# Finer-grained overlap in the expert phase: the gather semaphore split in two, list matmuls threaded one at a time, x waits per half, and the first low parts of w1 moved into the threshold search

A Trainium2 kernel in raw Bass, reviewed for correctness before it was run.

## The reference

~~~python
import numpy as np
import jax
import jax.numpy as jnp
def _softmax(x, axis=-1):
    return jax.nn.softmax(x, axis=axis)
def _gelu(x):
    return jax.nn.gelu(x, approximate=True)
def _silu(x):
    return jax.nn.silu(x)
def _sigmoid(x):
    return jax.nn.sigmoid(x)
def _layernorm(x, axis=-1, eps=1e-05):
    m = jnp.mean(x, axis=axis, keepdims=True)
    v = jnp.var(x, axis=axis, keepdims=True)
    return (x - m) / jnp.sqrt(v + eps)
def _scatter_add(tgt, idx, src, axis=0):
    return tgt.at[idx].add(src)
def _segment_sum(src, seg, n):
    return jax.ops.segment_sum(src, seg, n)
kernel_name = 'mk_xattn_ffn_d1_seqx_r4_6b9e56'
def setup_inputs(seed: int=0):
    np.random.seed(seed)
    _w = jnp.asarray
    def _rec_inputs():
        import jax
        import jax.numpy as jnp
        _rk = jax.random.key(seed)
        x = 7.22e-05 + 1 * jax.random.normal(jax.random.fold_in(_rk, 1), (4, 1024, 256), jnp.float32)
        _lenS = 1024 - jax.random.randint(jax.random.fold_in(_rk, 7), (4,), 0, max(1, 1024 // 4) + 1, jnp.int32)
        _lenS2 = 154 - jax.random.randint(jax.random.fold_in(_rk, 8), (4,), 0, max(1, 154 // 4) + 1, jnp.int32)
        _ctx_1024P = jax.random.normal(jax.random.fold_in(_rk, 11), (4, 16, 256), jnp.float32)
        _ctx_1024c = jax.random.dirichlet(jax.random.fold_in(_rk, 511), 0.3 * jnp.ones((16,), jnp.float32), (4, 154))
        _ctx_1024t = jnp.einsum('bsk,bkd->bsd', _ctx_1024c, _ctx_1024P)
        _ctx_1024t = _ctx_1024t * jax.lax.rsqrt(jnp.mean(jnp.square(_ctx_1024t)) + 1e-12) * 0.953939
        ctx_1024 = 4.13588e-05 + 0.999923 * (_ctx_1024t + 0.3 * jax.random.normal(jax.random.fold_in(_rk, 611), (4, 154, 256), jnp.float32))
        return (x, ctx_1024)
    x, ctx_1024 = _rec_inputs()
    def _L0_xattn_setup():
        import jax, jax.numpy as jnp
        import numpy as np
        B, L1, L2 = (4, 512, 512)
        INP1_DIM = INP2_DIM = 256
        QK_DIM = V_DIM = 256
        HEAD_N = 16
        QK_HEAD = QK_DIM // HEAD_N
        V_HEAD = V_DIM // HEAD_N
        SCALE = 1.0 / QK_HEAD ** 0.5
        def _linear_params(key, out_dim, in_dim):
            kw, kb = jax.random.split(key)
            bound = 1.0 / np.sqrt(in_dim)
            W = jax.random.uniform(kw, (out_dim, in_dim), jnp.float32, -bound, bound)
            b = jax.random.uniform(kb, (out_dim,), jnp.float32, -bound, bound)
            return (W, b)
        key = jax.random.key(seed)
        k1, k2, kq, kk, kv = jax.random.split(key, 5)
        inp1 = jax.random.normal(k1, (B, L1, INP1_DIM), jnp.float32)
        inp2 = jax.random.normal(k2, (B, L2, INP2_DIM), jnp.float32)
        Wq, bq = _linear_params(kq, QK_DIM, INP1_DIM)
        Wk, bk = _linear_params(kk, QK_DIM, INP2_DIM)
        Wv, bv = _linear_params(kv, V_DIM, INP2_DIM)
        return {'inp1': inp1, 'inp2': inp2, 'Wq': Wq, 'bq': bq, 'Wk': Wk, 'bk': bk, 'Wv': Wv, 'bv': bv, 'rescale_with_score': 1}
    _L0_xattn_all = _L0_xattn_setup()
    _L0_xattn_in = {k: v for k, v in _L0_xattn_all.items() if k in ('Wq', 'bq', 'Wk', 'bk', 'Wv', 'bv')}
    del _L0_xattn_all
    def _L0_ffn_setup():
        import jax, jax.numpy as jnp
        import numpy as np
        from math import ceil
        CAPACITY_FACTOR = 2.0
        MIN_CAPACITY = 4
        key = jax.random.key(seed)
        ks = jax.random.split(key, 4)
        B, S, D, Di, E = (4, 512, 256, 1024, 8)
        x = jax.random.normal(ks[0], (B, S, D), dtype=jnp.float32)
        Wr = jax.random.normal(ks[1], (D, E), dtype=jnp.float32) * D ** (-0.5)
        W1 = jax.random.normal(ks[2], (E, D, Di), dtype=jnp.float32) * D ** (-0.5)
        b1 = jnp.zeros((E, Di), dtype=jnp.float32)
        W2 = jax.random.normal(ks[3], (E, Di, D), dtype=jnp.float32) * Di ** (-0.5)
        b2 = jnp.zeros((E, D), dtype=jnp.float32)
        return {'x': x, 'Wr': Wr, 'W1': W1, 'b1': b1, 'W2': W2, 'b2': b2}
    _L0_ffn_all = _L0_ffn_setup()
    _L0_ffn_in = {k: v for k, v in _L0_ffn_all.items() if k in ('Wr', 'W1', 'b1', 'W2', 'b2')}
    del _L0_ffn_all
    return {'x': x, 'ctx_1024': ctx_1024, 'L0_xattn_Wq': _L0_xattn_in['Wq'], 'L0_xattn_bq': _L0_xattn_in['bq'], 'L0_xattn_Wk': _L0_xattn_in['Wk'], 'L0_xattn_bk': _L0_xattn_in['bk'], 'L0_xattn_Wv': _L0_xattn_in['Wv'], 'L0_xattn_bv': _L0_xattn_in['bv'], 'L0_ffn_Wr': _L0_ffn_in['Wr'], 'L0_ffn_W1': _L0_ffn_in['W1'], 'L0_ffn_b1': _L0_ffn_in['b1'], 'L0_ffn_W2': _L0_ffn_in['W2'], 'L0_ffn_b2': _L0_ffn_in['b2']}
def reference(x, ctx_1024, L0_xattn_Wq, L0_xattn_bq, L0_xattn_Wk, L0_xattn_bk, L0_xattn_Wv, L0_xattn_bv, L0_ffn_Wr, L0_ffn_W1, L0_ffn_b1, L0_ffn_W2, L0_ffn_b2):
    import jax
    import jax.numpy as jnp
    def _L0_xattn_ref(inp1, inp2, Wq, bq, Wk, bk, Wv, bv, rescale_with_score):
        import jax, jax.numpy as jnp
        import numpy as np
        B, L1, L2 = (4, 512, 512)
        INP1_DIM = INP2_DIM = 256
        QK_DIM = V_DIM = 256
        HEAD_N = 16
        QK_HEAD = QK_DIM // HEAD_N
        V_HEAD = V_DIM // HEAD_N
        SCALE = 1.0 / QK_HEAD ** 0.5
        def _linear_params(key, out_dim, in_dim):
            kw, kb = jax.random.split(key)
            bound = 1.0 / np.sqrt(in_dim)
            W = jax.random.uniform(kw, (out_dim, in_dim), jnp.float32, -bound, bound)
            b = jax.random.uniform(kb, (out_dim,), jnp.float32, -bound, bound)
            return (W, b)
        b, l1, _ = inp1.shape
        l2 = inp2.shape[1]
        q = (jnp.einsum('bld,ed->ble', inp1, Wq) + bq).reshape(b, l1, HEAD_N, QK_HEAD)
        k = (jnp.einsum('bmd,ed->bme', inp2, Wk) + bk).reshape(b, l2, HEAD_N, QK_HEAD)
        v = (jnp.einsum('bmd,ed->bme', inp2, Wv) + bv).reshape(b, l2, HEAD_N, V_HEAD)
        s = jax.nn.softmax(jnp.einsum('blhd,bmhd->blmh', q, k) * SCALE, axis=2)
        res = jnp.einsum('blmh,bmhd->blhd', s, v)
        if rescale_with_score:
            denom = jnp.sqrt(jnp.sum(s * s, axis=2))[..., None]
            res = res / denom
        return res.reshape(b, l1, -1)
    def _L0_ffn_ref(x, Wr, W1, b1, W2, b2):
        import jax, jax.numpy as jnp
        import numpy as np
        from math import ceil
        CAPACITY_FACTOR = 2.0
        MIN_CAPACITY = 4
        B, S, D = x.shape
        E = Wr.shape[1]
        N = B * S
        k = max(MIN_CAPACITY, ceil(N * CAPACITY_FACTOR / E))
        xt = x.reshape(N, D)
        scores = jax.nn.softmax(xt @ Wr, axis=-1)
        G, idx = jax.lax.top_k(scores.T, k)
        X_in = xt[idx]
        h = jax.nn.gelu(jnp.einsum('ekd,edh->ekh', X_in, W1) + b1[:, None, :], approximate=False)
        X_e = jnp.einsum('ekh,ehd->ekd', h, W2) + b2[:, None, :]
        contrib = (G[..., None] * X_e).reshape(E * k, D)
        out = jnp.zeros((N, D), dtype=x.dtype).at[idx.reshape(-1)].add(contrib)
        return out.reshape(B, S, D)
    x = x + _L0_xattn_ref(_layernorm(x, axis=-1), ctx_1024, L0_xattn_Wq, L0_xattn_bq, L0_xattn_Wk, L0_xattn_bk, L0_xattn_Wv, L0_xattn_bv, 1)
    x = x + _L0_ffn_ref(_layernorm(x, axis=-1), L0_ffn_Wr, L0_ffn_W1, L0_ffn_b1, L0_ffn_W2, L0_ffn_b2)
    return x
_drawn_inputs = setup_inputs
def setup_inputs(seed=0):
    import zlib
    import numpy as np
    out = dict(_drawn_inputs(seed))
    spreads = {'L0_ffn_b1': (0.0, 0.8), 'L0_ffn_b2': (0.0, 0.649)}
    factors = {'L0_xattn_bq': 6.439, 'L0_xattn_bk': 8.0}
    for name, (base, spread) in spreads.items():
        noise = np.random.default_rng([zlib.crc32(name.encode()), seed]).standard_normal(out[name].shape)
        drawn = base * np.exp(spread * noise) if base else spread * noise
        out[name] = jnp.asarray(drawn.astype(out[name].dtype))
    for name, factor in factors.items():
        out[name] = (out[name] * factor).astype(out[name].dtype)
    return out
~~~

## The kernel before

This version passed the check below.

Parts that the change does not touch are left out, as marked.

~~~python
import numpy as np
import concourse.bass as bass
from concourse import mybir
from contextlib import ExitStack
B, L1, L2, D = 4, 1024, 154, 256
H, DH = 16, 16
NE, DI, CAP = 8, 1024, 1024
P = 128
N = B * L1
CT = 512
TPC = CT // P
NCH = N // CT
NT = N // P
KD = D // P
REM = L2 - P
HPT = P // DH
NPAIR = H // 2
NQUAD = H // 4
MT = DI // P
ST = CAP // P
EPS = 1e-5
SCALE = 1.0 / DH ** 0.5
RSQRT_SEED = 0x5F3759DF
FIRST_LOADS = 11
EXPERT_STEPS = 19
PIECES = 8
HOTS = 4
PRIMED = {"logits_ready": 1, "x2T_ready": 1, "x2n_stored": 16}
DVE_STEPS = 38
ROUNDS = 8
SHIFTS = [26, 22, 18, 14, 10, 6, 2, 0]
MAX_GROUPS = [(0, 3), (3, 3), (6, 2)]
C_IDENT, C_ONES, C_BLOCK = 0, 128, 256
C_HALF = 384
C_HEAD = C_HALF + 2
C_ESC = C_HEAD + HPT
C_FIRST = C_ESC + 1
C_SUM = C_FIRST + NE
C_VR = C_SUM + 32
C_ALL = C_VR + H * 32
B_TRI, B_ONES, B_IOTA, B_TOK = 0, 128, 256, 384
B_IOTA8 = B_TOK + NT * 2
B_ALL = B_IOTA8 + ST
# ... lines 44 to 78 left out
class Tally:
# ... lines 80 to 92 left out
    def next(self, sem, k=1):
        self.wait(sem, self.add(sem, k))
    def loop(self, first, end, body):
        before = dict(self.n)
        with self.engine.Fori(0, end - first) as trip:
# ... lines 98 to 104 left out
def build_kernel(nc, x_d, ctx_d, wq_d, wk_d, wv_d, bq_d, bk_d, bv_d, wr_d, w1_d, b1_d, w2_d, b2_d,
# ... lines 106 to 108 left out
    ALU, ACT, AX = mybir.AluOpType, mybir.ActivationFunctionType, mybir.AxisListType.X
    ctx = ExitStack()
    with ctx:
        def sb(name, shape, dt, stack=ctx):
            return stack.enter_context(nc.sbuf_tensor(name, shape, dt))
        sems = {}
        def sem(name):
            sems[name] = ctx.enter_context(nc.semaphore(name))
            return sems[name]
        x2n_rows = nc.dram_tensor("x2n_rows", [N, D], f32, kind="Internal").ap()
# ... lines 119 to 218 left out
        bank = [ctx.enter_context(nc.psum_tensor(f"bank{i}", [P, 512], f32)) for i in range(8)]
        MAXB, SCB, OB, MISC = bank[0:2], bank[2:5], bank[5], bank[6:8]
        HIDB = [bank[i] for i in (0, 1, 2, 5)]
        YB, TURNB, LISTB = bank[3:5], bank[5:7], bank[7]
# ... lines 223 to 284 left out
        gates_split = sem("gates_split")
        w1_in = sem("w1_in")
        w2_in = sem("w2_in")
        b2_in = sem("b2_in")
        w1hi_ready = sem("w1hi_ready")
        w1lo_ready = sem("w1lo_ready")
        w2hi_ready = sem("w2hi_ready")
        w2lo_ready = sem("w2lo_ready")
        b1c_ready = sem("b1c_ready")
        hot_ready = sem("hot_ready")
        hot_hi_ready = sem("hot_hi_ready")
        values_ready = sem("values_ready")
        list_full = sem("list_full")
        list_ready = sem("list_ready")
        gathered = sem("gathered")
        x_turned = sem("x_turned")
        xhi_ready = sem("xhi_ready")
        xlo_ready = sem("xlo_ready")
        hidden_full = sem("hidden_full")
        gelu_done = sem("gelu_done")
        hid_ready = sem("hid_ready")
        y_full = sem("y_full")
        y_taken = sem("y_taken")
        y_ready = sem("y_ready")
# ... lines 309 to 315 left out
            q_stacked: 2 * 16 * 12, max_full: 48, max_free: 48, negmax_ready: 2,
            negmaxT_ready: 2, m_stacked: 32, score_full: 48, exp_done: 48, sq_done: 32,
            av_done: 8, o_copied: 8, ot_ready: 8, rs_ready: 2, res_ready: 2, x1_ready: 2,
            ln2_stats: 2, ln2_rstd: 2, x2n_ready: 2, x2T_ready: 4, x1_stored: 32,
            x2n_stored: 32, dve_step: DVE_STEPS, pool_step: 4,
        }.items()} | {"quads": 2 * NQUAD}
        per_expert = {s.name: k for s, k in {
            w1_in: 16, w2_in: 16, b2_in: 16, w1hi_ready: PIECES, w1lo_ready: PIECES,
            w2hi_ready: PIECES, w2lo_ready: PIECES, b1c_ready: 1, hot_ready: HOTS,
            hot_hi_ready: 1, values_ready: 1, list_full: 1, list_ready: 1, gathered: 16 * ST, x_turned: 4,
            xhi_ready: 4, xlo_ready: 4, hidden_full: 2 * MT, gelu_done: 2 * MT,
            hid_ready: 2 * MT, y_full: ST, y_taken: ST, y_ready: ST, scattered: 16 * ST,
            carried: 1 + ST, dve_step: EXPERT_STEPS,
        }.items()}
        def every_expert(tally, expert):
            tally.per_batch = per_expert
            expert(0, True)
            tally.loop(1, NE - 1, lambda e: expert(e, True))
            expert(NE - 1, False)
# ... lines 335 to 351 left out
        TILES = [(i, part) for i in range(2) for part in range(3)]
        block = ctx.enter_context(nc.Block())
        @block.sync
        def _(sp):
# ... lines 356 to 443 left out
            def load_w1(e):
                sp.dma_start(w1raw[:, :].rearrange("p (k n) -> p k n", k=KD),
                             w1_d[e].rearrange("(k p) n -> p k n", p=P)).then_inc(w1_in, 16)
            def load_w2(e):
                sp.dma_start(w2raw[:, :].rearrange("p (m n) -> p m n", m=MT),
# ... lines 449 to 466 left out
        def _(act):
# ... lines 468 to 478 left out
            def project_values():
                filled = take(1)
                tally.wait(v_ready, tally.add(v_staged) - 1)
                act.activation(vst[:, :, :], filled[:, :].rearrange("p (a e) -> p a e", a=2),
                               ACT.Copy).then_inc(v_staged, 1)
            def norm_turned():
                for d in range(KD):
                    act.activation(xnT[:, d, :], take(d)[:, :], ACT.Copy).then_inc(xnT_ready, 1)
            def queries():
                tally.wait(q_stacked, tally.n.get("q_stacked", 0))
# ... lines 489 to 492 left out
            def maxima():
                filled = take(1)
                tally.wait(m_stacked, tally.n.get("m_stacked", 0))
                act.activation(negmaxT[:, :], filled[0:32, :], ACT.Copy).then_inc(negmaxT_ready, 1)
                tally.add(m_stacked, 16)
            def exponential(quad, n):
# ... lines 499 to 505 left out
            def outputs(quad, parity):
                tally.next(av_done)
                act.activation(osb[:, parity, quad, :], OB[:, :], ACT.Copy).then_inc(o_copied, 1)
            def outputs_turned(t):
                filled = take(t % 2)
                if t == 0:
                    tally.wait(res_ready, tally.add(res_ready) - 1)
                act.activation(ot[:, t * H:(t + 1) * H, :],
                               filled[:, :].rearrange("p (h r) -> p h r", r=32)[:, :, 0:DH + 1],
                               ACT.Copy).then_inc(ot_ready, 1)
            def route_turned():
                for d in range(KD):
                    act.activation(x2T[:, d, :], take(d)[:, :], ACT.Copy).then_inc(x2T_ready, 1)
            def router_logits(g):
                act.activation(logits[:, bass.ds(g * TPC, TPC), :],
                               take(0)[:, 0:TPC * NE].rearrange("p (t e) -> p t e", e=NE),
                               ACT.Copy).then_inc(logits_ready, 1)
            act.wait_ge(ks_const_in, 16)
            act.activation(ks[96:128, :, :].rearrange("p a c -> p (a c)"),
                           sq[96:128, 0:6, :].rearrange("p a c -> p (a c)"), ACT.Copy)\
               .then_inc(ks_const, 1)
            act.wait_ge(first_in, 16 * FIRST_LOADS)
            third = B_ALL // 3
            for i, s in enumerate((logits_ready, x2T_ready, x2n_stored)):
                act.activation(cb[:, i * third:(i + 1) * third], osb[:, 0, 0, i * third:(i + 1) * third],
                               ACT.Copy).then_inc(s, PRIMED[s.name])
            project_keys()
            project_values()
# ... lines 534 to 536 left out
            def chunk(b, g, parity, has):
                for slot in range(3 * NQUAD):
                    quad, r = slot // 3, slot % 3
                    if r == 0 and (quad >= 2 or has["finish"]):
                        outputs((quad + 2) % NQUAD, parity if quad >= 2 else 1 - parity)
                    for n in (2 * r, 2 * r + 1):
                        exponential(quad, n)
                    if has["prepare"]:
# ... lines 545 to 548 left out
                        if slot == 9:
                            maxima()
                    if has["route"] and slot == 3:
                        route_turned()
                    if has["finish"] and 4 <= slot < 4 + TPC:
                        outputs_turned(slot - 4)
                    if has["route"] and slot == 8:
                        router_logits(g - 2)
                    if parity == 0 and has["load"]:
                        if slot == 10:
                            project_keys()
                        if slot == 11:
                            project_values()
            every_chunk(tally, chunk)
            outputs(NQUAD - 2, 1)
            outputs(NQUAD - 1, 1)
            for t in range(TPC):
                outputs_turned(t)
            for g in (NCH - 2, NCH - 1):
                route_turned()
                router_logits(g)
            attention_over(act)
            act.wait_ge(maxima_taken, 1)
            act.activation(exps[:, :, :], scores[:, :, :], ACT.Exp).then_inc(exps_ready, 1)
            act.wait_ge(scores_ready, 1)
            for k in range(1, NCH, 2):
                act.activation(copies[:, k * TPC:(k + 1) * TPC, :]
                               .rearrange("p t (e j) -> p t e j", e=NE),
                               scores[:, :, k * TPC:(k + 1) * TPC].rearrange("p e (t a) -> p t e a", a=1)
                               .broadcast_to([P, TPC, NE, P // NE]), ACT.Copy).then_inc(copies_ready, 1)
            for k in range(1, NCH, 2):
                act.wait_ge(copies_turned, k + 1)
                act.activation(scoresT[:, k * CT:(k + 1) * CT], bank[k][:, :], ACT.Copy)\
                   .then_inc(scoresT_ready, 1)
            def split_w1():
                tally.next(w1_in, 16)
                n = KD * DI // PIECES
                for i in range(PIECES):
                    act.activation(w1s[0][:, i * n:(i + 1) * n], w1raw[:, i * n:(i + 1) * n],
                                   ACT.Copy).then_inc(w1hi_ready, 1)
            def split_w2(i):
                if i == 0:
                    tally.next(w2_in, 16)
                n = MT * D // PIECES
                act.activation(w2s[0][:, i * n:(i + 1) * n], w2raw[:, i * n:(i + 1) * n],
                               ACT.Copy).then_inc(w2hi_ready, 1)
            def split_x(g):
                h, d = g // KD, g % KD
                tally.next(x_turned)
                act.activation(xt[0][:, d, h * CT:(h + 1) * CT], TURNB[g % 2][:, :], ACT.Copy)\
                   .then_inc(xhi_ready, 1)
            def expert(e, has_next):
                for k in range(2 * MT):
                    tally.next(hidden_full)
                    if k == 0:
                        tally.next(b1c_ready)
                    tally.wait(hid_ready, tally.add(hid_ready) - 4)
                    act.activation(hact[:, k % 4, :], HIDB[k % 4][:, :], ACT.Gelu,
                                   bias=b1c[:, k % MT:k % MT + 1]).then_inc(gelu_done, 1)
                    if 3 <= k < 3 + PIECES:
                        split_w2(k - 3)
                if has_next:
                    split_w1()
                    for g in range(4):
                        split_x(g)
            split_w1()
            for g in range(4):
                split_x(g)
            every_expert(tally, expert)
        @block.tensor
        def _(pe):
            tally = Tally(pe, per_batch)
            def so_far(*events):
                for s in events:
                    tally.wait(s, tally.n.get(s.name, 0))
            def project_keys():
                tally.next(ctx_in, 16)
                so_far(ot_ready, klo_ready, logits_ready)
                for et in range(KD):
                    for d in range(KD):
# ... lines 629 to 634 left out
            def project_values():
                so_far(v_staged, negmaxT_ready)
                for part, (a, b) in enumerate(((0, P), (L2, L2 + P))):
                    for d in range(KD):
# ... lines 639 to 642 left out
            def turn(src, ready, k_ready, free):
                tally.next(ready)
                so_far(*free)
                for d in range(KD):
                    for t in range(TPC):
# ... lines 648 to 654 left out
            def queries():
                so_far(xnT_ready)
                for et in range(KD):
                    for d in range(KD):
# ... lines 659 to 662 left out
            GROUPS = [(t, et, j, n) for t in range(TPC) for et in range(KD) for j, n in MAX_GROUPS]
            def scores_for_maxima(first, end):
                for k in range(first, end):
                    t, et, j, n = GROUPS[k]
                    if k == 0:
# ... lines 668 to 745 left out
            def chunk(b, g, parity, has):
# ... lines 747 to 750 left out
                for slot in range(3 * NQUAD):
# ... lines 752 to 768 left out
                    if has["route"] and slot == 3:
                        route_turned()
                    if has["finish"] and 4 <= slot < 4 + TPC:
                        outputs_turned(slot - 4, 1 - parity)
                    if has["route"] and slot == 8:
                        router_logits()
                    if parity == 0 and has["load"]:
                        if slot == 10:
                            project_keys()
                        if slot == 11:
                            project_values()
                    if k is not None:
                        scores_for_maxima(k + 2, k + 3)
                    if slot == 3 and parity == 0:
                        tally.wait(v_ready, tally.n["v_ready"])
                    if quad > 0 or has["finish"]:
# ... lines 785 to 812 left out
                return pe.matmul(to[:, 0:NE * NT], cb[:, B_ONES:B_ONES + P],
                                 before[:, :, :].rearrange("p e t -> p (e t)"), start=False, stop=True)
            pe.wait_ge(same_ready, 1)
            pe.matmul(bank[3][:, 0:NE], cb[:, B_ONES:B_ONES + P], cum_over[:, :, NT - 1],
                      start=True, stop=True)
            ranks(bank[4], same).then_inc(same_ranked, 1)
            pe.wait_ge(taken_ready, 1)
            ranks(bank[5], taken).then_inc(taken_ranked, 1)
            SPLITS = ((0, 0), (0, 1), (1, 0))
            def list_tokens(first, end):
                if first == 0:
                    tally.next(hot_ready, HOTS)
                    tally.next(values_ready)
                for t in range(first, end):
                    last = pe.matmul(LISTB[:, 0:ST * 5], hot_lo[:, t, :],
                                     values[:, t, :, :].rearrange("p k v -> p (k v)"),
                                     start=(t == 0), stop=(t == NT - 1))
                if end == NT:
                    last.then_inc(list_full, 1)
            def turn_x(g):
                h, d = g // KD, g % KD
                if g == 0:
                    tally.next(gathered, 16 * ST)
                tally.wait(xlo_ready, tally.add(xlo_ready) - 2)
                for t in range(TPC):
                    last = pe.transpose(TURNB[g % 2][:, t * P:(t + 1) * P],
                                        xg[:, h * TPC + t, d * P:(d + 1) * P], ident)
                last.then_inc(x_turned, 1)
            def expert(e, has_next):
                for k in range(2 * MT):
                    h, m = k // MT, k % MT
                    if k == 0:
                        tally.next(w1hi_ready, PIECES)
                        tally.next(w1lo_ready, PIECES)
                        tally.add(xhi_ready, 4)
                        tally.wait(xlo_ready, tally.n["xlo_ready"])
                    tally.wait(gelu_done, tally.add(gelu_done) - 4)
                    for i, (a, b) in enumerate(SPLITS):
                        for d in range(KD):
                            at = d * DI + m * P
                            last = pe.matmul(HIDB[k % 4][:, :], w1s[a][:, at:at + P],
                                             xt[b][:, d, h * CT:(h + 1) * CT],
                                             start=(i == 0 and d == 0), stop=(i == 2 and d == KD - 1))
                    last.then_inc(hidden_full, 1)
                    if has_next and 4 <= k < 8:
                        list_tokens((k - 4) * NT // 4, (k - 3) * NT // 4)
                for n in range(ST):
                    if n == 0:
                        tally.next(w2hi_ready, PIECES)
                        tally.next(w2lo_ready, PIECES)
                    if n % TPC == 0:
                        tally.next(hid_ready, MT)
                    tally.wait(y_taken, tally.add(y_taken) - 2)
                    for m in range(MT):
                        for i, (a, b) in enumerate(SPLITS):
                            last = pe.matmul(YB[n % 2][:, 0:D], hid[a][:, m, n * P:(n + 1) * P],
                                             w2s[b][:, m * D:(m + 1) * D],
                                             start=(m == 0 and i == 0), stop=(m == MT - 1 and i == 2))
                    last.then_inc(y_full, 1)
                    if has_next and 3 <= n < 7:
                        turn_x(n - 3)
            list_tokens(0, NT)
            for g in range(4):
                turn_x(g)
            every_expert(tally, expert)
        @block.vector
        def _(dve):
            tally = Tally(dve, per_batch)
            def step(ins):
                ins.then_inc(dve_step, 1)
                tally.add(dve_step)
            def settle():
                tally.wait(dve_step, tally.n["dve_step"])
            def so_far(*events):
                for s in events:
                    tally.wait(s, tally.n.get(s.name, 0))
# ... lines 889 to 897 left out
            def normalise(k, to, src, rstd_sem, done):
                tally.next(rstd_sem)
                for t in range(TPC):
                    last = dve.tensor_scalar(to[:, t, :], src[:, t, :], mv[:, k, t, 0:1],
                                             rstd[:, k, t:t + 1], ALU.subtract, ALU.mult)
                last.then_inc(done, 1)
                tally.add(done)
# ... lines 905 to 907 left out
            def first_norm(parity):
                so_far(xnT_ready)
                normalise(0, xn, xc[:, parity], ln1_rstd, xn_ready)
                tally.add(xnT_ready, KD)
            def keys():
                tally.next(khi_ready, KD)
                for et in range(KD):
                    dve.scalar_tensor_tensor(klo[:, et, :], MISC[0][:, et * 256:et * 256 + L2],
                                             bk[:, et:et + 1], khi[:, et, :].bitcast(f32),
                                             ALU.add, ALU.subtract).then_inc(klo_ready, 1)
                    tally.add(klo_ready)
            def stage_keys():
# ... lines 920 to 923 left out
                last.then_inc(kbd_ready, 1)
                so_far(*ks_in)
                for part, src in enumerate((khi, klo)):
                    for s in range(2):
# ... lines 928 to 936 left out
                for s in ks_in:
                    tally.add(s, 16 * 6)
            def values():
                tally.next(v_staged)
                so_far(av_done)
# ... lines 942 to 957 left out
            def maxima(place_values=False):
# ... lines 959 to 974 left out
                dve.scalar_tensor_tensor(negmax[:, :, 1, :], maxes[:, :, :], -1.0,
                                         negmax[:, :, 0, :].bitcast(f32), ALU.mult,
                                         ALU.subtract).then_inc(negmax_ready, 1)
                tally.add(negmaxT_ready)
            def rescale():
# ... lines 980 to 1031 left out
            def chunk(b, g, parity, has):
# ... lines 1033 to 1038 left out
                if has["prepare"]:
                    maxima(place_values=(parity == 0 and has["finish"]))
                if has["load"]:
                    first_statistics(parity)
# ... lines 1043 to 1048 left out
                if has["finish"]:
                    residual()
                if has["load"] and parity == 0:
                    stage_keys()
            every_chunk(tally, chunk)
# ... lines 1054 to 1063 left out
            dve.tensor_tensor(scores[:, :, :], turned,
                              best[:, 0:1, :].broadcast_to(over_t), ALU.subtract)\
               .then_inc(maxima_taken, 1)
            dve.wait_ge(exps_ready, 1)
# ... lines 1068 to 1078 left out
                                .rearrange("p t (e j) -> p t e j", e=NE),
                                scores[:, :, k * TPC:(k + 1) * TPC].rearrange("p e (t a) -> p t e a", a=1)
                                .broadcast_to([P, TPC, NE, P // NE])).then_inc(copies_ready, 1)
            dve.memset(found[:, :], 0)
            for k in range(0, NCH, 2):
                dve.wait_ge(copies_turned, k + 1)
                dve.tensor_copy(scoresT[:, k * CT:(k + 1) * CT], bank[k][:, :])\
                   .then_inc(scoresT_ready, 1)
            dve.wait_ge(scoresT_ready, NCH)
            for r in range(ROUNDS):
                grain = float(1 << SHIFTS[r])
                step(dve.tensor_tensor(found[:, 1:2], found[:, 0:1], ci[:, r:r + 1], ALU.bitwise_or))
                settle()
                step(dve.tensor_scalar(above[:, :], scoresT[:, :], found[:, 1:2].bitcast(f32), 0.0,
                                       ALU.is_ge, ALU.add, accum_out=count[:, 0:1]))
                settle()
                dve.tensor_scalar(count[:, 1:2], count[:, 0:1], float(CAP), None, ALU.is_ge)\
                   .then_inc(feasible, 1)
                dve.wait_ge(counted, r + 1)
                times = 1.0 if SHIFTS[r] else 0.25
                step(dve.tensor_scalar(found[:, 2:3], bank[r % 2][:, 0:1], grain * times, -grain,
                                       ALU.mult, ALU.add))
                settle()
                step(dve.tensor_tensor(found[:, 0:1], found[:, 0:1], found[:, 2:3], ALU.bitwise_or))
                settle()
            dve.tensor_copy(wide[:, :], found[:, 0:1].bitcast(f32).broadcast_to([P, P]))\
               .then_inc(wide_ready, 1)
            dve.wait_ge(thr_turned, 1)
# ... lines 1107 to 1119 left out
            settle()
            dve.tensor_tensor(before[:, :, :], cum[:, :, :], same[:, :, :], ALU.subtract)\
               .then_inc(same_ready, 1)
            dve.wait_ge(same_ranked, 1)
# ... lines 1124 to 1134 left out
            settle()
            dve.tensor_tensor(before[:, :, :], cum[:, :, :], taken[:, :, :], ALU.subtract)\
               .then_inc(taken_ready, 1)
            dve.wait_ge(taken_ranked, 1)
# ... lines 1139 to 1150 left out
            def hot_slots(e, i):
                n = NT // HOTS
                dve.tensor_tensor(hot_lo[:, i * n:(i + 1) * n, :],
                                  cb[:, B_IOTA:B_IOTA + P].rearrange("p (a k) -> p a k", a=1)
                                  .broadcast_to([P, n, P]),
                                  slot_lo[:, e, i * n:(i + 1) * n].rearrange("p (t a) -> p t a", a=1)
                                  .broadcast_to([P, n, P]), ALU.is_equal).then_inc(hot_ready, 1)
            def high_slots(e):
                so_far(values_ready)
                dve.tensor_tensor(hot_hi[:, :, :],
                                  cb[:, B_IOTA8:B_IOTA8 + ST].rearrange("p (a k) -> p a k", a=1)
                                  .broadcast_to([P, NT, ST]),
                                  slot_hi[:, e, :].rearrange("p (t a) -> p t a", a=1)
                                  .broadcast_to([P, NT, ST]), ALU.is_equal).then_inc(hot_hi_ready, 1)
                tally.add(values_ready)
            def take_list():
                tally.next(list_full)
                step(dve.tensor_copy(packed[:, :, :].rearrange("p k v -> p (k v)"),
                                     LISTB[:, 0:ST * 5]))
                settle()
                so_far(gathered)
                step(dve.tensor_tensor(gate_next[:, :], packed[:, :, 3], packed[:, :, 4], ALU.add))
                settle()
                dve.tensor_tensor(gate_next[:, :], gate_next[:, :], packed[:, :, 2], ALU.add)
                dve.scalar_tensor_tensor(tok_next[:, :], packed[:, :, 1], float(P), packed[:, :, 0],
                                         ALU.mult, ALU.add).then_inc(list_ready, 1)
                tally.add(list_ready)
                tally.add(gathered, 16 * ST)
            def keep_list():
                so_far(list_ready)
                so_far(scattered)
                dve.tensor_copy(tok_now[:, :], tok_next[:, :])
                step(dve.tensor_copy(gate_now[:, :], gate_next[:, :]))
                settle()
                tally.add(scattered, 16 * ST)
            def take_bias(e):
                dve.tensor_copy(b1c[:, :], b1[:, e, :]).then_inc(b1c_ready, 1)
            def low_w(i, raw, parts, hi_ready, lo_ready):
                n = raw.shape[1] // PIECES
                tally.next(hi_ready)
                cols = slice(i * n, (i + 1) * n)
                dve.tensor_tensor(parts[1][:, cols], raw[:, cols], parts[0][:, cols].bitcast(f32),
                                  ALU.subtract).then_inc(lo_ready, 1)
            def low_x(g):
                h, d = g // KD, g % KD
                tally.next(xhi_ready)
                cols = slice(h * CT, (h + 1) * CT)
                dve.tensor_tensor(xt[1][:, d, cols], TURNB[g % 2][:, :],
                                  xt[0][:, d, cols].bitcast(f32), ALU.subtract).then_inc(xlo_ready, 1)
            def expert(e, has_next):
                for k in range(2 * MT):
                    h, m = k // MT, k % MT
                    cols = slice(h * CT, (h + 1) * CT)
                    tally.next(gelu_done)
                    step(dve.tensor_copy(hid[0][:, m, cols], hact[:, k % 4, :]))
                    if has_next and k == 0:
                        high_slots(e + 1)
                    if has_next and k < HOTS:
                        hot_slots(e + 1, k)
                    if 4 <= k < 4 + PIECES:
                        low_w(k - 4, w2raw, w2s, w2hi_ready, w2lo_ready)
                    settle()
                    dve.tensor_tensor(hid[1][:, m, cols], hact[:, k % 4, :],
                                      hid[0][:, m, cols].bitcast(f32), ALU.subtract)\
                       .then_inc(hid_ready, 1)
                    if k == 7:
                        keep_list()
                    if has_next and k == 8:
                        take_list()
                if has_next:
                    take_bias(e + 1)
                for n in range(ST):
                    if n == 0:
                        tally.next(b2_in, 16)
                    tally.next(y_full)
                    dve.tensor_tensor(y[:, n, :], YB[n % 2][:, 0:D], b2c[:, :], ALU.add)\
                       .then_inc(y_taken, 1)
                    if has_next and n < PIECES // 2:
                        for i in (2 * n, 2 * n + 1):
                            low_w(i, w1raw, w1s, w1hi_ready, w1lo_ready)
                    tally.next(y_taken)
                    dve.tensor_scalar(y[:, n, :], y[:, n, :], gate_now[:, n:n + 1], None, ALU.mult)\
                       .then_inc(y_ready, 1)
                    if has_next and 3 <= n < 7:
                        low_x(n - 3)
            high_slots(0)
            for i in range(HOTS):
                hot_slots(0, i)
            take_bias(0)
            for i in range(PIECES):
                low_w(i, w1raw, w1s, w1hi_ready, w1lo_ready)
            take_list()
            for g in range(4):
                low_x(g)
            every_expert(tally, expert)
        @block.gpsimd
        def _(pool):
            tally = Tally(pool, per_batch)
            def so_far(*events):
                for s in events:
                    tally.wait(s, tally.n.get(s.name, 0))
# ... lines 1252 to 1258 left out
            def squares(quad, between=None):
                tally.wait(av_done, tally.add("quads") - 2)
                base = tally.n.get("exp_done", 0)
                for i in range(2):
                    for part in range(2):
# ... lines 1264 to 1266 left out
                        pool.tensor_tensor(sq[:, (quad % 2) * 4 + 2 * i + part, :], e, e, ALU.mult)\
                            .then_inc(sq_done, 1)
                        if between and (i, part) == (0, 1):
                            between()
                tally.add(exp_done, 6)
            def rescaled():
                tally.next(rs_ready)
                so_far(x1_ready)
                pool.tensor_tensor(res[:, :, :], ot[:, :, 0:DH],
                                   rs[:, :].rearrange("p (h a) -> p h a", a=1)
# ... lines 1277 to 1304 left out
            for i in range(3):
                pool.tensor_copy(gate3[:, :, :, i], rest[:, :, :]).then_inc(gates_split, 1)
                pool.wait_ge(gates_split, 2 * i + 1)
                if i < 2:
                    pool.tensor_tensor(gate_rest[:, :, :], rest[:, :, :], gate3[:, :, :, i],
                                       ALU.subtract).then_inc(gates_split, 1)
                    pool.wait_ge(gates_split, 2 * i + 2)
                rest = gate_rest
            def list_values(e):
                so_far(list_full)
                tally.next(hot_hi_ready)
                for first, n, src in ((0, 2, cb[:, B_TOK:B_TOK + 2 * NT]
                                       .rearrange("p (t a v) -> p t a v", a=1, v=2)),
                                      (2, 3, gate3[:, e, :, :].rearrange("p t (a v) -> p t a v", a=1))):
                    last = pool.tensor_tensor(values[:, :, :, first:first + n],
                                              hot_hi[:, :, :].rearrange("p t (k a) -> p t k a", a=1)
                                              .broadcast_to([P, NT, ST, n]),
                                              src.broadcast_to([P, NT, ST, n]), ALU.mult)
                last.then_inc(values_ready, 1)
                tally.add(list_full)
            def carry():
                so_far(carried)
                pool.tensor_tensor(carrier[:, 1:2], carrier[:, 0:1], carrier[:, 0:1], ALU.mult)\
                    .then_inc(carried, 1)
                tally.add(carried)
            def gather():
                tally.next(list_ready)
                so_far(x_turned)
                carry()
                for n in range(ST):
                    pool.indirect_dma_start(xg[:, n, :], None, x2n_rows[:, :],
                                            bass.IndirectOffsetOnAxis(tok_next[:, n:n + 1], axis=0))\
                        .then_inc(gathered, 16)
                tally.add(x_turned, 4)
            def scatter():
                for n in range(ST):
                    tally.next(y_ready)
                    carry()
                    pool.indirect_dma_start(out_d[:, :],
                                            bass.IndirectOffsetOnAxis(tok_now[:, n:n + 1], axis=0),
                                            y[:, n, :], None, compute_op=ALU.add)\
                        .then_inc(scattered, 16)
            def expert(e, has_next):
                if has_next:
                    list_values(e + 1)
                    gather()
# ... lines 1351 to 1355 left out
def kernel(x, ctx_1024, L0_xattn_Wq, L0_xattn_bq, L0_xattn_Wk, L0_xattn_bk, L0_xattn_Wv, L0_xattn_bv,
# ... lines 1357 to 1369 left out
    arrays = {
# ... lines 1371 to 1378 left out
        "w1": array(L0_ffn_W1),
        "b1": array(array(L0_ffn_b1).reshape(NE, MT, P).transpose(2, 0, 1)),
        "w2": array(L0_ffn_W2), "b2": array(L0_ffn_b2),
        "cf": cf, "cb": cb, "ci": ci, "ck": ck,
    }
    nc = _bacc.Bacc("TRN2", target_bir_lowering=False, num_devices=1)
    args = [nc.dram_tensor(f"{k}_dram", a.shape, _mybir.dt.from_np(a.dtype), kind="ExternalInput").ap()
            for k, a in arrays.items()]
    out = nc.dram_tensor("out_dram", (N, D), _mybir.dt.float32, kind="ExternalOutput").ap()
# ... lines 1388 to 1391 left out
~~~

## The change

The change aims to shorten PE stalls around each expert. The gathered rows now signal in two halves, so turning the first half and the first eight hidden blocks need only that half of x. The token-list matmuls are threaded one at a time between the hidden matmuls, starting at block `LISTS_AT`. The low parts of the first expert's w1 are computed inside the threshold search, where VectorE would otherwise wait for each count.

~~~diff
--- before.py
+++ after.py
@@ -23,8 +23,9 @@
 RSQRT_SEED = 0x5F3759DF
 FIRST_LOADS = 11
 EXPERT_STEPS = 19
 PIECES = 8
+LISTS_AT = 6
 HOTS = 4
 PRIMED = {"logits_ready": 1, "x2T_ready": 1, "x2n_stored": 16}
 DVE_STEPS = 38
 ROUNDS = 8
@@ -295,9 +296,9 @@
         hot_hi_ready = sem("hot_hi_ready")
         values_ready = sem("values_ready")
         list_full = sem("list_full")
         list_ready = sem("list_ready")
-        gathered = sem("gathered")
+        gathered = [sem("gathered0"), sem("gathered1")]
         x_turned = sem("x_turned")
         xhi_ready = sem("xhi_ready")
         xlo_ready = sem("xlo_ready")
         hidden_full = sem("hidden_full")
@@ -321,9 +322,9 @@
         }.items()} | {"quads": 2 * NQUAD}
         per_expert = {s.name: k for s, k in {
             w1_in: 16, w2_in: 16, b2_in: 16, w1hi_ready: PIECES, w1lo_ready: PIECES,
             w2hi_ready: PIECES, w2lo_ready: PIECES, b1c_ready: 1, hot_ready: HOTS,
-            hot_hi_ready: 1, values_ready: 1, list_full: 1, list_ready: 1, gathered: 16 * ST, x_turned: 4,
+            hot_hi_ready: 1, values_ready: 1, list_full: 1, list_ready: 1, gathered[0]: 8 * ST, gathered[1]: 8 * ST, x_turned: 4,
             xhi_ready: 4, xlo_ready: 4, hidden_full: 2 * MT, gelu_done: 2 * MT,
             hid_ready: 2 * MT, y_full: ST, y_taken: ST, y_ready: ST, scattered: 16 * ST,
             carried: 1 + ST, dve_step: EXPERT_STEPS,
         }.items()}
@@ -566,8 +567,14 @@
                 outputs_turned(t)
             for g in (NCH - 2, NCH - 1):
                 route_turned()
                 router_logits(g)
+            def split_w1():
+                tally.next(w1_in, 16)
+                n = KD * DI // PIECES
+                for i in range(PIECES):
+                    act.activation(w1s[0][:, i * n:(i + 1) * n], w1raw[:, i * n:(i + 1) * n],
+                                   ACT.Copy).then_inc(w1hi_ready, 1)
             attention_over(act)
             act.wait_ge(maxima_taken, 1)
             act.activation(exps[:, :, :], scores[:, :, :], ACT.Exp).then_inc(exps_ready, 1)
             act.wait_ge(scores_ready, 1)
@@ -579,14 +586,9 @@
             for k in range(1, NCH, 2):
                 act.wait_ge(copies_turned, k + 1)
                 act.activation(scoresT[:, k * CT:(k + 1) * CT], bank[k][:, :], ACT.Copy)\
                    .then_inc(scoresT_ready, 1)
-            def split_w1():
-                tally.next(w1_in, 16)
-                n = KD * DI // PIECES
-                for i in range(PIECES):
-                    act.activation(w1s[0][:, i * n:(i + 1) * n], w1raw[:, i * n:(i + 1) * n],
-                                   ACT.Copy).then_inc(w1hi_ready, 1)
+            split_w1()
             def split_w2(i):
                 if i == 0:
                     tally.next(w2_in, 16)
                 n = MT * D // PIECES
@@ -610,9 +612,8 @@
                 if has_next:
                     split_w1()
                     for g in range(4):
                         split_x(g)
-            split_w1()
             for g in range(4):
                 split_x(g)
             every_expert(tally, expert)
         @block.tensor
@@ -818,22 +819,22 @@
             ranks(bank[4], same).then_inc(same_ranked, 1)
             pe.wait_ge(taken_ready, 1)
             ranks(bank[5], taken).then_inc(taken_ranked, 1)
             SPLITS = ((0, 0), (0, 1), (1, 0))
-            def list_tokens(first, end):
-                if first == 0:
-                    tally.next(hot_ready, HOTS)
+            def list_tokens(t):
+                if t == 0:
                     tally.next(values_ready)
-                for t in range(first, end):
-                    last = pe.matmul(LISTB[:, 0:ST * 5], hot_lo[:, t, :],
-                                     values[:, t, :, :].rearrange("p k v -> p (k v)"),
-                                     start=(t == 0), stop=(t == NT - 1))
-                if end == NT:
+                if t % (NT // HOTS) == 0:
+                    tally.next(hot_ready)
+                last = pe.matmul(LISTB[:, 0:ST * 5], hot_lo[:, t, :],
+                                 values[:, t, :, :].rearrange("p k v -> p (k v)"),
+                                 start=(t == 0), stop=(t == NT - 1))
+                if t == NT - 1:
                     last.then_inc(list_full, 1)
             def turn_x(g):
                 h, d = g // KD, g % KD
-                if g == 0:
-                    tally.next(gathered, 16 * ST)
+                if d == 0:
+                    tally.next(gathered[h], 8 * ST)
                 tally.wait(xlo_ready, tally.add(xlo_ready) - 2)
                 for t in range(TPC):
                     last = pe.transpose(TURNB[g % 2][:, t * P:(t + 1) * P],
                                         xg[:, h * TPC + t, d * P:(d + 1) * P], ident)
@@ -843,20 +844,23 @@
                     h, m = k // MT, k % MT
                     if k == 0:
                         tally.next(w1hi_ready, PIECES)
                         tally.next(w1lo_ready, PIECES)
-                        tally.add(xhi_ready, 4)
+                        tally.wait(xlo_ready, tally.n["xlo_ready"] - 2)
+                    if k == MT:
                         tally.wait(xlo_ready, tally.n["xlo_ready"])
                     tally.wait(gelu_done, tally.add(gelu_done) - 4)
                     for i, (a, b) in enumerate(SPLITS):
                         for d in range(KD):
                             at = d * DI + m * P
                             last = pe.matmul(HIDB[k % 4][:, :], w1s[a][:, at:at + P],
                                              xt[b][:, d, h * CT:(h + 1) * CT],
                                              start=(i == 0 and d == 0), stop=(i == 2 and d == KD - 1))
-                    last.then_inc(hidden_full, 1)
-                    if has_next and 4 <= k < 8:
-                        list_tokens((k - 4) * NT // 4, (k - 3) * NT // 4)
+                            if i == 2 and d == KD - 1:
+                                last.then_inc(hidden_full, 1)
+                            t = (k - LISTS_AT) * 6 + i * KD + d
+                            if has_next and 0 <= t < NT:
+                                list_tokens(t)
                 for n in range(ST):
                     if n == 0:
                         tally.next(w2hi_ready, PIECES)
                         tally.next(w2lo_ready, PIECES)
@@ -870,9 +874,10 @@
                                              start=(m == 0 and i == 0), stop=(m == MT - 1 and i == 2))
                     last.then_inc(y_full, 1)
                     if has_next and 3 <= n < 7:
                         turn_x(n - 3)
-            list_tokens(0, NT)
+            for t in range(NT):
+                list_tokens(t)
             for g in range(4):
                 turn_x(g)
             every_expert(tally, expert)
         @block.vector
@@ -1084,8 +1089,14 @@
                 dve.wait_ge(copies_turned, k + 1)
                 dve.tensor_copy(scoresT[:, k * CT:(k + 1) * CT], bank[k][:, :])\
                    .then_inc(scoresT_ready, 1)
             dve.wait_ge(scoresT_ready, NCH)
+            def low_w(i, raw, parts, hi_ready, lo_ready):
+                n = raw.shape[1] // PIECES
+                tally.next(hi_ready)
+                cols = slice(i * n, (i + 1) * n)
+                dve.tensor_tensor(parts[1][:, cols], raw[:, cols], parts[0][:, cols].bitcast(f32),
+                                  ALU.subtract).then_inc(lo_ready, 1)
             for r in range(ROUNDS):
                 grain = float(1 << SHIFTS[r])
                 step(dve.tensor_tensor(found[:, 1:2], found[:, 0:1], ci[:, r:r + 1], ALU.bitwise_or))
                 settle()
@@ -1093,8 +1104,9 @@
                                        ALU.is_ge, ALU.add, accum_out=count[:, 0:1]))
                 settle()
                 dve.tensor_scalar(count[:, 1:2], count[:, 0:1], float(CAP), None, ALU.is_ge)\
                    .then_inc(feasible, 1)
+                low_w(r, w1raw, w1s, w1hi_ready, w1lo_ready)
                 dve.wait_ge(counted, r + 1)
                 times = 1.0 if SHIFTS[r] else 0.25
                 step(dve.tensor_scalar(found[:, 2:3], bank[r % 2][:, 0:1], grain * times, -grain,
                                        ALU.mult, ALU.add))
@@ -1167,16 +1179,17 @@
                 tally.next(list_full)
                 step(dve.tensor_copy(packed[:, :, :].rearrange("p k v -> p (k v)"),
                                      LISTB[:, 0:ST * 5]))
                 settle()
-                so_far(gathered)
+                so_far(*gathered)
                 step(dve.tensor_tensor(gate_next[:, :], packed[:, :, 3], packed[:, :, 4], ALU.add))
                 settle()
                 dve.tensor_tensor(gate_next[:, :], gate_next[:, :], packed[:, :, 2], ALU.add)
                 dve.scalar_tensor_tensor(tok_next[:, :], packed[:, :, 1], float(P), packed[:, :, 0],
                                          ALU.mult, ALU.add).then_inc(list_ready, 1)
                 tally.add(list_ready)
-                tally.add(gathered, 16 * ST)
+                for s in gathered:
+                    tally.add(s, 8 * ST)
             def keep_list():
                 so_far(list_ready)
                 so_far(scattered)
                 dve.tensor_copy(tok_now[:, :], tok_next[:, :])
@@ -1184,14 +1197,8 @@
                 settle()
                 tally.add(scattered, 16 * ST)
             def take_bias(e):
                 dve.tensor_copy(b1c[:, :], b1[:, e, :]).then_inc(b1c_ready, 1)
-            def low_w(i, raw, parts, hi_ready, lo_ready):
-                n = raw.shape[1] // PIECES
-                tally.next(hi_ready)
-                cols = slice(i * n, (i + 1) * n)
-                dve.tensor_tensor(parts[1][:, cols], raw[:, cols], parts[0][:, cols].bitcast(f32),
-                                  ALU.subtract).then_inc(lo_ready, 1)
             def low_x(g):
                 h, d = g // KD, g % KD
                 tally.next(xhi_ready)
                 cols = slice(h * CT, (h + 1) * CT)
@@ -1214,9 +1221,9 @@
                                       hid[0][:, m, cols].bitcast(f32), ALU.subtract)\
                        .then_inc(hid_ready, 1)
                     if k == 7:
                         keep_list()
-                    if has_next and k == 8:
+                    if has_next and k == LISTS_AT + 6:
                         take_list()
                 if has_next:
                     take_bias(e + 1)
                 for n in range(ST):
@@ -1236,10 +1243,8 @@
             high_slots(0)
             for i in range(HOTS):
                 hot_slots(0, i)
             take_bias(0)
-            for i in range(PIECES):
-                low_w(i, w1raw, w1s, w1hi_ready, w1lo_ready)
             take_list()
             for g in range(4):
                 low_x(g)
             every_expert(tally, expert)
@@ -1333,9 +1338,9 @@
                 carry()
                 for n in range(ST):
                     pool.indirect_dma_start(xg[:, n, :], None, x2n_rows[:, :],
                                             bass.IndirectOffsetOnAxis(tok_next[:, n:n + 1], axis=0))\
-                        .then_inc(gathered, 16)
+                        .then_inc(gathered[n // TPC], 16)
                 tally.add(x_turned, 4)
             def scatter():
                 for n in range(ST):
                     tally.next(y_ready)
~~~

## The check

The check is the build for the chip, then a run in the instruction-level simulator with its race detector on. The run must end, and the outputs must be finite and agree with the reference within bounds. The ways it can end:

A. it passes
B. a data race: two accesses to the same memory (SBUF, PSUM or DRAM) that nothing orders, a PSUM bank conflict among them
C. a semaphore race: a wait that different increments can meet, or an increment or clear that is not ordered with a wait and can change what the wait sees
D. deadlock or hang: instructions wait on each other for ever, whether the build finds the cycle, the simulator stops, or the run times out
E. NaN or inf turns up in an output or on the way
F. wrong values: finite, but they differ from the reference by more than the check allows
G. a read of memory that was never written or still holds another tile's data, or an access out of bounds
H. the build refuses the kernel: no space, an operand or instruction that the hardware rules do not allow, or a check of the builder such as low-precision accumulation
I. the chip stops the program with an error

## The review, before the run

**Place of least trust: bank 5.** `HIDB = [bank[i] for i in (0, 1, 2, 5)]` and `TURNB = bank[5:7]`, so `HIDB[3]` and `TURNB[0]` are the same bank.
- `turn_x(0)` and `turn_x(2)` write bank 5. ACT reads it in `split_x` and DVE reads it in `low_x`. Hidden blocks k = 3, 7, 11 and 15 write it again.
- The old code waited at k == 0 for every `xlo_ready`, so `low_x(2)`, and `split_x(2)` before it, had finished with bank 5. The new wait is `tally.n["xlo_ready"] - 2`, which covers `low_x(0)` and `low_x(1)` only. The full wait comes at `k == MT`, which is 8, after the k = 3 write.

Each PE wait between `turn_x(2)` and the k = 3 matmul, checked for cover:
- `turn_x(3)` waits for `xlo_ready` minus 2, which is `low_x(1)`.
- y block 7 waits for `y_taken` of block 5. DVE issues that before `low_x(2)`, which sits at the end of its n = 5 step.
- The `w1lo_ready` pieces finish at DVE's n = 3, before `low_x(0)`.
- `gelu_done` at k = 3 is `add - 4`. That is 0 in expert 0, and the previous expert's last gelu afterwards.
- The first gelu of the new expert, which follows `split_x(3)` on ACT, is awaited only at k = 4.

So nothing orders the k = 3 `start` matmul after ACT's and DVE's reads of `TURNB[0]` for g = 2. In the prologue, `turn_x(0..3)` runs straight into `expert(0)` with `xlo_ready >= 2`, so the hole is open from the first expert. Three blocks of matmuls probably give the readers time in practice, so the values may well come out right. The missing edge remains, and so does a possible bank conflict. The Trainium skill's PSUM page says TensorE writing a bank while VectorE or ScalarE reads it is a collision, not a stall.

**x halves as data.** Blocks k < 8 read h = 0, written by g = 0 and 1. Blocks k >= 8 read h = 1, written by g = 2 and 3. The new waits are right for `xt` itself. `low_x` follows `xhi_ready`, so dropping `tally.add(xhi_ready, 4)` on PE loses no ordering.

**gathered.** `n // TPC` sends four DMAs of 16 to each semaphore, 64 = `8 * ST`. PE waits for 64 at g = 0 and at g = 2. `take_list` waits for both before overwriting `tok_next`, and adds 64 to each. Safe.

**List matmuls.** t = (k-6)*6 + i*2 + d covers 0 to 31 once, from k = 6 to k = 11. `hot_ready` is taken at t = 0, 8, 16, 24, four times for `HOTS` = 4. `values_ready` is taken once and `list_full` is raised once. `take_list` at k = 12 follows t = 31 and cannot block PE. The next `hot_slots` come after that `list_full` wait, so `hot_lo` is free. LISTB is bank 7, outside HIDB, so a `start` in one group clears nothing in the other. The two groups were already open together before.

**DVE order.** `keep_list` at k = 7 still precedes `take_list`. The steps are 16 + 1 + 2 = 19 = `EXPERT_STEPS`.

**Early `low_w`.** `ROUNDS` = `PIECES` = 8, so the counts match. ACT's `split_w1` keeps its place in ACT's order, after the `scoresT` copies that DVE has already awaited. It needs only `w1_in`, so no cycle is visible. ACT could already write `w1s[0]` during the rounds; that `w1s[1]` is equally free then rests on allocation lines not shown. This is a small residual risk.

**Numerics, shapes, space.** The arithmetic is the same, with no new tensors and one more semaphore.

Chances: A 9%, B 81%, C 2%, D 3%, E 1%, F 2%, G 1%, H 1%, I 0%.

Forecast: B.

## The result

The version failed with a data race.

~~~text
PsumBankConflict: PSUM bank conflict (core 0): PE WRITE(bank5) and the earlier Activation READ(bank5) both use PSUM bank 5, partitions 0-31, and nothing orders them: the earlier instruction is Activation instruction #356 and engine PE is only synchronized with Activation instructions through #355. Two engines may not access one 2048-byte PSUM bank within the same 32-partition quadrant at the same time, reads included and whether or not their bytes overlap (here partitions 0-127 on Activation and 0-127 on PE): the bank is one single-ported RAM per partition and the hardware does not arbitrate. On trn2 the NEFF runs to completion and NRT reports TRAINIUM_NC_ERROR_TYPE_PSUM_COLLISION (NRT_EXEC_COMPLETED_WITH_ERR, code 1004), a colliding read can return corrupted data and a colliding Activation or DVE write is mostly dropped; measured for every pairing of a PE write, an Activation read or write and a DVE read or write in one block, clean across quadrants and across banks. Order the two with a semaphore wait, or put them on different banks. (neuron-cc's scheduler fences such pairs, in a pass concourse does not run; Tile serializes the accesses to each PSUM bank.)
Prior Instruction I-1212 : ACT Activation wait:S[x_turned]>=3 out=[dt.float32r@xt0_set+512:[[2048, 128], [1, 512]]] in=[dt.float32@bank5_set:[[512, 128], [1, 512]], 0, 1, 0] func=ActivationFunctionType.Copy  update:S[xhi_ready]++1
Current Instruction I-3606 :  PE Matmult out=[dt.float32@bank5_set:[[512, 128], [1, 512]]] in=[dt.float32r@xt0_set:[[2048, 128], [1, 512]], dt.float32r@w1s0_set+384:[[2048, 128], [1, 128]]] start_tensor_calc=True stop_tensor_calc=False tile_size=(128, 128) tile_position=(0, 0) 
~~~

## The repair

A later version passed the same check. Against the failing version:

~~~diff
--- before.py
+++ after.py
@@ -840,19 +840,19 @@
                                         xg[:, h * TPC + t, d * P:(d + 1) * P], ident)
                 last.then_inc(x_turned, 1)
             def expert(e, has_next):
                 for k in range(2 * MT):
                     h, m = k // MT, k % MT
                     if k == 0:
                         tally.next(w1hi_ready, PIECES)
                         tally.next(w1lo_ready, PIECES)
                         tally.wait(xlo_ready, tally.n["xlo_ready"] - 2)
-                    if k == MT:
+                    if k == 3:
                         tally.wait(xlo_ready, tally.n["xlo_ready"])
                     tally.wait(gelu_done, tally.add(gelu_done) - 4)
                     for i, (a, b) in enumerate(SPLITS):
                         for d in range(KD):
                             at = d * DI + m * P
                             last = pe.matmul(HIDB[k % 4][:, :], w1s[a][:, at:at + P],
                                              xt[b][:, d, h * CT:(h + 1) * CT],
                                              start=(i == 0 and d == 0), stop=(i == 2 and d == KD - 1))
                             if i == 2 and d == KD - 1:
~~~

## Why

Two names cover one bank. `HIDB = [bank[i] for i in (0, 1, 2, 5)]` makes `HIDB[3]` bank 5, and the second value, `bank[5:7]`, in `YB, TURNB, LISTB = bank[3:5], bank[5:7], bank[7]` makes `TURNB[0]` bank 5 as well. `turn_x(2)` fills bank 5. `split_x(2)` on ACT and then `low_x(2)` on DVE read it. Hidden block k = 3 then writes it with a `start` matmul.

Before the change, PE waited at k == 0 for `tally.n["xlo_ready"]`, which is 4 in expert 0. That count needs `low_x(2)`, which waits for the third `xhi_ready` and so for `split_x(2)`. The wait was therefore ordering the data of `xt` and also the reuse of bank 5.

The change kept the data order only: minus 2 at k == 0, and the full count at `k == MT`, which is 8. Block 3 falls between the two.

The counts in expert 0:
- The four `turn_x` calls before the experts wait for `xlo_ready` at -1, 0, 1 and 2.
- The new wait at k == 0 is 4 - 2 = 2, which adds nothing.
- `gelu_done` at k = 3 is 4 - 4 = 0, so it holds nothing.
- The `w1hi_ready` and `w1lo_ready` waits at k == 0 concern work that ACT and DVE issue before any `split_x` or `low_x`.

So, of the readers of the turned banks, PE knows only that those up to `low_x(1)` are done, and through it `split_x(1)`.

The tool's text agrees on each point:
- The earlier instruction waits for `S[x_turned]>=3` and writes `xt0_set+512`, which is h = 1, d = 0. That is `split_x(2)`, by count the third turn, made before the experts.
- The later one writes bank 5 from `xt0_set` at offset 0 and `w1s0_set+384`, which is 3 * 128 with d = 0. That is block k = 3, with `start_tensor_calc=True`.
- It belongs to expert 0, because the wait for `gelu_done` at k = 4 would already carry PE past `split_x(2)`.
- PE is ordered through ACT #355, one before #356. In ACT's code order that is `split_x(1)`.

The same matmul is equally unordered after DVE's read in `low_x(2)`. The message names only the ACT pair.

The repair is one line: `if k == MT:` becomes `if k == 3:`. PE now waits for all of `xlo_ready` before block 3 issues. `xlo_ready` at 4 means that `low_x(3)` is done. `low_x(2)` raised the count before it and had itself waited for `split_x(2)`. Both readers of bank 5 are thus finished. Since 3 comes before 8, the same wait still covers the h = 1 data. This adds a true ordering edge, so it is a cure. Its cost is that blocks 3 to 7 can no longer overlap the work of DVE on the second half of x (`low_x` for g = 2 and 3), nor block 3 that of ACT (`split_x` for g = 2 and 3).

For bank 5 alone a count one lower would do at k == 3, with the full wait kept at `k == MT`; this was not run.

The split of `gathered`, the threaded `list_tokens`, the early `low_w` and the move of `split_w1` stand unchanged in the version that passed, so they have no part in the fault. The removed `tally.add(xhi_ready, 4)` on PE was only a count, and no PE line shown waits on it.

The evidence does not settle whether the two accesses overlapped in simulated time, nor whether any value would have come out wrong.

## On a chip

Yes, if the timing brings them together: the Trainium skill's PSUM page records that a TensorE write and a ScalarE or VectorE read on one bank and quadrant raise a collision error that the hardware does not arbitrate, and that the reader mostly gets wrong data. A matmul that lands before the late read would also replace the turned x with hidden sums, which follows from the code. How often either would happen on a chip is not shown.

## The review in hindsight

The review named the fault, the bank and the letter. The deciding step was to treat the old wait at k == 0 as guarding two things, the data in `xt` and the reuse of bank 5 through `HIDB[3]` and `TURNB[0]`. It then went through other PE waits before block 3: `turn_x(3)`, y block 7, the `w1lo_ready` pieces, and `gelu_done` at `add - 4`. It left out y block 6, which waits for `y_taken` of block 4, and `w1hi_ready`, which ACT raises before `split_x`. None of these reaches `low_x(2)`, and the tool's "only synchronized with Activation instructions through #355" is that same result.

It also saw that the hole is open from the first expert, which is where the message falls. Its statement that three blocks of matmuls "probably give the readers time in practice" rests on no timing shown. It did not carry the forecast, which stood on the missing edge. The residual doubt about `w1s[1]` being free during the rounds is answered, as far as this check goes, by the repaired version, which keeps that code and passed.

## What to carry to other kernels

When a wait is lowered or moved later, list everything the old wait ordered, not only the data it is named for. Here it also guarded the reuse of a PSUM bank that appears under two names. Expand every bank alias to its number, find the first write to each shared bank after the lowered wait, and check with real counts that some wait before that write reaches the last reader on every engine.
